# Row-maximum stage of the attention phase: zero candidates moved into the chunk-maxima buffer, two reductions replace the four-step chain, negation moved to the evacuation copy

A Trainium2 kernel in raw Bass, reviewed for correctness before it was run.

## The reference

~~~python
import numpy as np
import jax
import jax.numpy as jnp
def _softmax(x, axis=-1):
    return jax.nn.softmax(x, axis=axis)
def _gelu(x):
    return jax.nn.gelu(x, approximate=True)
def _silu(x):
    return jax.nn.silu(x)
def _sigmoid(x):
    return jax.nn.sigmoid(x)
def _layernorm(x, axis=-1, eps=1e-05):
    m = jnp.mean(x, axis=axis, keepdims=True)
    v = jnp.var(x, axis=axis, keepdims=True)
    return (x - m) / jnp.sqrt(v + eps)
def _scatter_add(tgt, idx, src, axis=0):
    return tgt.at[idx].add(src)
def _segment_sum(src, seg, n):
    return jax.ops.segment_sum(src, seg, n)
kernel_name = 'mk_recurrent_d1_jaxref_r4_f56dfe'
def setup_inputs(seed: int=0):
    np.random.seed(seed)
    _w = jnp.asarray
    def _L0_attn_setup():
        import jax, jax.numpy as jnp
        import numpy as np
        HEADS = 16
        key = jax.random.key(seed)
        ks = jax.random.split(key, 5)
        B, T, D = (2, 512, 512)
        s = 0.02
        return {'x': jax.random.normal(ks[0], (B, T, D), dtype=jnp.float32), 'Wq': jax.random.normal(ks[1], (D, D), dtype=jnp.float32) * s, 'Wk': jax.random.normal(ks[2], (D, D), dtype=jnp.float32) * s, 'Wv': jax.random.normal(ks[3], (D, D), dtype=jnp.float32) * s, 'Wo': jax.random.normal(ks[4], (D, D), dtype=jnp.float32) * s}
    _L0_attn_in = _L0_attn_setup()
    def _L0_ffn_setup():
        import jax, jax.numpy as jnp
        import numpy as np
        LN_EPS = 1e-05
        Q_EPS = 1e-05
        def ternary_quantize(w):
            scale = jnp.mean(jnp.abs(w))
            return jnp.clip(jnp.round(w / (scale + Q_EPS)), -1.0, 1.0)
        def layernorm(x, gamma, beta):
            mu = jnp.mean(x, axis=-1, keepdims=True)
            var = jnp.mean(jnp.square(x - mu), axis=-1, keepdims=True)
            return (x - mu) * jax.lax.rsqrt(var + LN_EPS) * gamma + beta
        key = jax.random.key(seed)
        k_x, k_w = jax.random.split(key)
        B, S, D_IN, D_OUT = (4, 512, 512, 512)
        x = jax.random.normal(k_x, (B, S, D_IN), dtype=jnp.float32)
        std = np.sqrt(2.0 / D_OUT).astype(np.float32)
        weight = jax.random.normal(k_w, (D_OUT, D_IN), dtype=jnp.float32) * std
        bias = jnp.zeros((D_OUT,), dtype=jnp.float32)
        ln_gamma = jnp.ones((D_IN,), dtype=jnp.float32)
        ln_beta = jnp.zeros((D_IN,), dtype=jnp.float32)
        return {'x': x, 'weight': weight, 'bias': bias, 'ln_gamma': ln_gamma, 'ln_beta': ln_beta}
    _L0_ffn_in = _L0_ffn_setup()
    _d = {'L0_attn_x': _L0_attn_in['x'], 'L0_attn_Wq': _L0_attn_in['Wq'], 'L0_attn_Wk': _L0_attn_in['Wk'], 'L0_attn_Wv': _L0_attn_in['Wv'], 'L0_attn_Wo': _L0_attn_in['Wo'], 'L0_ffn_weight': _L0_ffn_in['weight'], 'L0_ffn_bias': _L0_ffn_in['bias'], 'L0_ffn_ln_gamma': _L0_ffn_in['ln_gamma'], 'L0_ffn_ln_beta': _L0_ffn_in['ln_beta']}
    _x0 = _d['L0_attn_x']
    _d['L0_attn_x'] = jax.random.normal(jax.random.fold_in(jax.random.key(seed), 1), (2, 2048, 512), dtype=_x0.dtype)
    del _x0
    return _d
def reference(L0_attn_x, L0_attn_Wq, L0_attn_Wk, L0_attn_Wv, L0_attn_Wo, L0_ffn_weight, L0_ffn_bias, L0_ffn_ln_gamma, L0_ffn_ln_beta):
    def _L0_attn_ref(x, Wq, Wk, Wv, Wo):
        import jax, jax.numpy as jnp
        import numpy as np
        HEADS = 16
        B, T, _ = x.shape
        H = HEADS
        Dh = Wq.shape[1] // H
        q = (x @ Wq).reshape(B, T, H, Dh)
        k = (x @ Wk).reshape(B, T, H, Dh)
        v = (x @ Wv).reshape(B, T, H, Dh)
        scores = jnp.einsum('bthd,bshd->bhts', q, k)
        mask = jnp.tril(jnp.ones((T, T), dtype=scores.dtype))
        scores = scores * mask
        attn = jax.nn.softmax(scores / T ** 0.5, axis=-1)
        out = jnp.einsum('bhts,bshd->bthd', attn, v).reshape(B, T, H * Dh)
        return out @ Wo
    def _L0_ffn_ref(x, weight, bias, ln_gamma, ln_beta):
        import jax, jax.numpy as jnp
        import numpy as np
        LN_EPS = 1e-05
        Q_EPS = 1e-05
        def ternary_quantize(w):
            scale = jnp.mean(jnp.abs(w))
            return jnp.clip(jnp.round(w / (scale + Q_EPS)), -1.0, 1.0)
        def layernorm(x, gamma, beta):
            mu = jnp.mean(x, axis=-1, keepdims=True)
            var = jnp.mean(jnp.square(x - mu), axis=-1, keepdims=True)
            return (x - mu) * jax.lax.rsqrt(var + LN_EPS) * gamma + beta
        xn = layernorm(x, ln_gamma, ln_beta)
        w_q = ternary_quantize(weight)
        return jnp.einsum('bsi,oi->bso', xn, w_q) + bias
    x = L0_attn_x
    xn = _layernorm(x, axis=-1)
    s = _L0_attn_ref(xn, L0_attn_Wq, L0_attn_Wk, L0_attn_Wv, L0_attn_Wo)
    g = _silu(_L0_ffn_ref(xn, L0_ffn_weight, L0_ffn_bias, L0_ffn_ln_gamma, L0_ffn_ln_beta))
    x = x + s * g
    return x
_drawn_inputs = setup_inputs
def setup_inputs(seed=0):
    import zlib
    import numpy as np
    out = dict(_drawn_inputs(seed))
    spreads = {'L0_ffn_bias': (0.0, 0.8), 'L0_ffn_ln_gamma': (1.0, 0.6), 'L0_ffn_ln_beta': (0.0, 0.8)}
    factors = {'L0_attn_Wq': 8.0, 'L0_attn_Wk': 8.0}
    for name, (base, spread) in spreads.items():
        noise = np.random.default_rng([zlib.crc32(name.encode()), seed]).standard_normal(out[name].shape)
        drawn = base * np.exp(spread * noise) if base else spread * noise
        out[name] = jnp.asarray(drawn.astype(out[name].dtype))
    for name, factor in factors.items():
        out[name] = (out[name] * factor).astype(out[name].dtype)
    return out
~~~

## The kernel before

This version passed the check below.

Parts that the change does not touch are left out, as marked.

~~~python
from contextlib import ExitStack
import concourse.bass as bass
from concourse import mybir
F32 = mybir.dt.float32
F32R = mybir.dt.float32r
BF16 = mybir.dt.bfloat16
F16 = mybir.dt.float16
ACT = mybir.ActivationFunctionType
ALU = mybir.AluOpType
AX = mybir.AxisListType
P = 128
B, T, D, H = 2, 2048, 512, 16
DH = D // H
KT = D // P
HQ = P // DH
NQ = H // HQ
NQUAD = B * NQ
CW = 512
NCH = T // CW
CT = CW // P
NT = T // P
SCALE = float(T) ** -0.5
EPS = 1e-5
BIG = 1e30
STACK = 3 * DH
MROW = STACK
NSTEP = sum(CT * c + CT for c in range(NCH))
STEPS = [(c, j) for c in range(NCH) for j in range(CT * c + CT)]
NPAIR = HQ // 2
START = 8
GROUPS = STEPS[::2]
NG = len(GROUPS)
FIRST = [GROUPS.index((c, 0)) for c in range(NCH)]
HALF = NT // 2
RING = 4
NBS = 3
NDIAG = NCH * CT
def max_banks():
    banks = []
    for h in range(HQ):
        for i in range(NT):
            for f in range((i + 1) // CT):
                banks.append(([(h, i, f * CW, CW)], slice(h, h + 1), slice(i * CT + f, i * CT + f + 1)))
    for r in range(1, CT):
        w = r * P
        for half in range(2):
            tiles = [i for i in range(half * HALF, (half + 1) * HALF) if (i + 1) % CT == r]
            per = max(1, min(len(tiles), CW // w))
            for a in range(0, len(tiles), per):
                part = tiles[a:a + per]
                slots = [i * CT + (i + 1) // CT for i in part]
                heads = CW // (w * len(part))
                for h in range(0, HQ, heads):
                    banks.append(([(h + x, i, (i + 1) // CT * CW, w) for x in range(heads) for i in part],
                                  slice(h, h + heads), slice(slots[0], slots[-1] + 1, CT * CT + 1)))
    return banks
def diagonal(seg):
    h, tile, k0, w = seg
    return k0 + w == (tile + 1) * P
def half_of(bank):
    return bank[0][0][1] // HALF
MAXB = sorted(max_banks(), key=half_of)
NMB = len(MAXB)
NLOW = sum(half_of(bank) == 0 for bank in MAXB)
def width(s):
    c, j = STEPS[s]
    return CW - max(0, j - CT * c) * P
def on_diagonal(s):
    c, j = STEPS[s]
    return j >= CT * c
# ... lines 71 to 77 left out
OWN_STEPS = 7
TURN_LAG = 4
def step_time(s):
    return width(s) + P
OWN = NMB * sum(step_time(s) for s in range(OWN_STEPS)) // sum(step_time(s) for s in range(NSTEP))
UPFRONT = NMB - OWN
# ... lines 84 to 93 left out
ORDER = max_order()
# ... lines 95 to 103 left out
SLOTS = max_slots()
# ... lines 105 to 112 left out
ENTRIES, ENTRY = max_entries()
NUP = sum(qn < 0 for qn, _ in ENTRY)
def max_bank(n):
    return n % (2 * NBS) if n < NUP else n % NBS
def used_before(n):
# ... lines 118 to 125 left out
def build(nc, x, Wq, Wk, Wv, Wo, Wf, bias, gamma, beta, out):
    top = ExitStack()
    with top:
        def sem(name):
            return top.enter_context(nc.semaphore(name))
        def sbuf(stack, name, shape, dt):
            return stack.enter_context(nc.sbuf_tensor(name, shape, dt))
        def psum(stack, name, shape):
            return stack.enter_context(nc.psum_tensor(name, shape, F32))
        q_hi = nc.dram_tensor("q_hi", [B * D, T], F32).ap()
        q_lo = nc.dram_tensor("q_lo", [B * D, T], F32).ap()
        k_hi = nc.dram_tensor("k_hi", [B * D, T], F32).ap()
        k_lo = nc.dram_tensor("k_lo", [B * D, T], F32).ap()
        v_quad = nc.dram_tensor("v_quad", [NQUAD * P, NT * P], F32).ap()
        v_cum = nc.dram_tensor("v_cum", [B * D, T], F32).ap()
        m_rows = nc.dram_tensor("m_rows", [NQUAD * 2 * HQ, T // 2], F32).ap()
        gate = nc.dram_tensor("gate", [B * T, D], F32).ap()
        num_t = nc.dram_tensor("num_t", [B * D, T], F32).ap()
        l_rows = nc.dram_tensor("l_rows", [B * H, T], F32).ap()
        r_rows = nc.dram_tensor("r_rows", [B * H, T], F32).ap()
# ... lines 146 to 181 left out
        psW = psT[3]
        pa.close()
        pc = ExitStack()
        Qs, Ks, Vs = [], [], []
        for i in range(2):
            Qs.append(sbuf(pc, f"Qs{i}", [P, HQ, T], F32R))
            Ks.append(sbuf(pc, f"Ks{i}", [P, HQ, T], F32R))
            Vs.append(sbuf(pc, f"Vs{i}", [P, NT, P], F32))
        Pb = [sbuf(pc, f"Pb{i}", [P, HQ, CW], F32) for i in range(RING)]
        acc = [[sbuf(pc, f"acc{i}_{p}", [P, 2, CW], F32) for p in range(NPAIR)] for i in range(2)]
        cum = [sbuf(pc, f"cum{i}", [P, CW], F32) for i in range(2)]
        E = [sbuf(pc, f"E{i}", [P, CW], F32) for i in range(2)]
        later = sbuf(pc, "later", [P, CW], F16)
        tot = sbuf(pc, "tot", [P, 1], F32)
        negm = sbuf(pc, "negm", [P, CW], BF16)
        zrow = sbuf(pc, "zrow", [P, HQ, NT], F32)
        mx = sbuf(pc, "mx", [P, HQ * NT, CT], F32)
        mred = sbuf(pc, "mred", [P, HQ * NT], F32)
        mmax = sbuf(pc, "mmax", [P, HQ * NT], F32)
        mneg = sbuf(pc, "mneg", [P, 2 * HQ * NT], F32R)
        mrow = [[sbuf(pc, f"mrow{half}_{i}", [HQ * HALF, P], F32R) for i in range(2)] for half in range(2)]
        psS = [psum(pc, f"psS{i}", [P, CW]) for i in range(NBS)]
        psM = [psum(pc, f"psM{i}", [P, CW]) for i in range(NBS)]
        psO = psum(pc, "psO", [P, CW])
        psL = psum(pc, "psL", [P, CW])
        pc.close()
        pd = ExitStack()
        lr = sbuf(pd, "lr", [P, H * T // P], F32)
        wo_h = sbuf(pd, "wo_h", [P, KT, D], F32R)
        wo_l = sbuf(pd, "wo_l", [P, KT, D], F32R)
        ac = [sbuf(pd, f"ac{i}", [P, KT, CW], F32) for i in range(2)]
        rb = [sbuf(pd, f"rb{i}", [P, KT, CW], F32) for i in range(2)]
        ah = [sbuf(pd, "ah0", [P, KT, CW], F32R)]
        al = [sbuf(pd, "al0", [P, KT, CW], F32R)]
        wo_s = rb[1]
        ac += [sbuf(pd, f"ac{i}", [P, KT, CW], F32) for i in range(2, NCH)]
        rb += [sbuf(pd, f"rb{i}", [P, KT, CW], F32) for i in range(2, NCH)]
        ah.append(sbuf(pd, "ah1", [P, KT, CW], F32R))
        al.append(sbuf(pd, "al1", [P, KT, CW], F32R))
        xr = [sbuf(pd, f"xr{i}", [P, CT, D], F32) for i in range(2)]
        gr = [sbuf(pd, f"gr{i}", [P, CT, D], F32) for i in range(2)]
# ... lines 223 to 248 left out
        yf_done = sem("yf_done")
        yh_done = sem("yh_done")
        yl_done = sem("yl_done")
        hi_done = sem("hi_done")
        lo_done = sem("lo_done")
        st_out = [sem(f"st_out{i}") for i in range(4)]
        vs_done = sem("vs_done")
        vs_out = sem("vs_out")
        cs_done = sem("cs_done")
        carry_done = sem("carry_done")
        cs_out = [sem(f"cs_out{i}") for i in range(NQ)]
        zb_done = sem("zb_done")
        gs_done = sem("gs_done")
        gs_out = [sem(f"gs_out{i}") for i in range(2)]
        const_c = sem("const_c")
        FOR_MAXIMA, FOR_SCORES = 6, 8
        kq_low = [sem(f"kq_low{i}") for i in range(2)]
        kq_high = [sem(f"kq_high{i}") for i in range(2)]
        v_in = [sem(f"v_in{i}") for i in range(2)]
        cum_in = [sem(f"cum_in{i}") for i in range(2)]
        tot_in = sem("tot_in")
        M_full = sem("M_full")
        mx_done = sem("mx_done")
        mred_done = sem("mred_done")
        mneg_done = sem("mneg_done")
        mrow_done = sem("mrow_done")
        mrow_in = sem("mrow_in")
        m0_out = sem("m0_out")
        e_in = [sem(f"e_in{i}") for i in range(2)]
        S_full = sem("S_full")
        exp_done = sem("exp_done")
        pool_waited = sem("pool_waited")
        pe_waited = sem("pe_waited")
        sp_waited = sem("sp_waited")
        pv_done = sem("pv_done")
        sel_done = sem("sel_done")
        later_done = sem("later_done")
        sum_done = sem("sum_done")
        L_full = sem("L_full")
        E_done = sem("E_done")
# ... lines 289 to 315 left out
        NTU = 2 * KT
        NPU = 3 * KT + CT
        NCHUNK = B * NCH
# ... lines 319 to 347 left out
        WIDE = STEPS.index((2, 0)) * HQ
# ... lines 349 to 358 left out
        def _(sp):
# ... lines 360 to 371 left out
            def batch(b, more):
                for c in range(NCH):
# ... lines 374 to 378 left out
                    for k in range(2 * NQ):
                        hi, lo = (q_hi, q_lo) if k < NQ else (k_hi, k_lo)
                        rows = bass.ds(b * D + (k % NQ) * P, P)
                        sp.wait_ge(hi_done, n * 2 * NQ + k + 1)
                        sp.dma_start(hi[rows, cols], st_hi[k % 4][:].bitcast(F32)).then_inc(st_out[k % 4], 16)
                        sp.wait_ge(lo_done, n * 2 * NQ + k + 1)
                        sp.dma_start(lo[rows, cols], st_lo[k % 4][:].bitcast(F32)).then_inc(st_out[k % 4], 16)
                    sp.wait_ge(vs_done, (n + 1) * CT)
                    for m in range(NQ):
# ... lines 388 to 392 left out
                    for m in range(NQ):
                        sp.wait_ge(cs_done, START + n * NQ + m + 1)
                        sp.dma_start(v_cum[bass.ds(b * D + m * P, P), cols], cs[m][:]).then_inc(cs_out[m], 16)
            batches(sp, batch)
            phase_a_over(sp)
            def load_half(qn, par, half):
                cols = slice(half * T // 2, (half + 1) * T // 2)
                def heads(a):
                    return a[bass.ds(qn * P, P), cols].rearrange("(h d) t -> d h t", d=DH)
                into = (kq_low, kq_high)[half][par]
                for g, (qa, ka) in enumerate(((q_hi, k_hi), (q_lo, k_hi), (q_hi, k_lo))):
                    rows = slice(g * DH, (g + 1) * DH)
                    sp.dma_start(Qs[par][rows, :, cols].bitcast(F32), heads(qa)).then_inc(into, 16)
                    sp.dma_start(Ks[par][rows, :, cols].bitcast(F32), heads(ka)).then_inc(into, 16)
            def load_values(qn, par):
                sp.dma_start(Vs[par][:], v_quad[bass.ds(qn * P, P), :].rearrange("p (j n) -> p j n", n=P)).then_inc(v_in[par], 16)
            def store_maxima(m, half):
                e, cols = 2 * m + half, slice(half * T // 2, (half + 1) * T // 2)
                sp.wait_ge(mrow_done, START + 2 * e + 1)
                for h in range(HQ):
                    sp.dma_start(Qs[m % 2][MROW:MROW + 1, h, cols].bitcast(F32),
                                 mrow[half][0][h * HALF:(h + 1) * HALF, :].bitcast(F32)).then_inc(mrow_in, 16)
                sp.wait_ge(mrow_done, START + 2 * e + 2)
                sp.dma_start(m_rows[bass.ds(e * HQ, HQ), :].rearrange("h (i p) -> (h i) p", p=P), mrow[half][1][:].bitcast(F32)).then_inc(m0_out, 16)
            def load_chunk(m, c):
                i, cols = c % 2, slice(c * CW, (c + 1) * CW)
                sp.wait_ge(ost_out[i], START + (m * (NCH // 2) + c // 2) * 16)
                sp.dma_start(cum[i][:], v_cum[bass.ds(m * P, P), cols]).then_inc(cum_in[i], 16)
                if c == 0:
                    sp.wait_ge(sub_done, START + m * NCH)
# ... lines 423 to 427 left out
                for h in range(HQ):
                    sp.dma_start(E[i][h * DH:(h + 1) * DH, :],
                                 m_rows[bass.ds(e * HQ + h, 1), part].broadcast_to([DH, CW])).then_inc(e_in[i], 16)
            def store_chunk(qn, c):
                i, cols = c % 2, slice(c * CW, (c + 1) * CW)
                sp.wait_ge(ost_done, START + qn * NCH + c + 1).then_inc(sp_waited, 1)
                sp.dma_start(num_t[bass.ds(qn * P, P), cols], cum[i][:]).then_inc(ost_out[i], 16)
                sp.wait_ge(lst_done, START + qn * NCH + c + 1).then_inc(sp_waited, 1)
                sp.dma_start(l_rows[bass.ds(qn * HQ, HQ), cols], E[i][::DH, :]).then_inc(lst_out[i], 16)
            for half in range(2):
                load_half(0, 0, half)
# ... lines 439 to 456 left out
            def quad(qn, par, more, follows):
# ... lines 458 to 490 left out
                if qn + 2 < NQUAD:
                    sp.wait_ge(pv_done, START + qn * NSTEP + STEPS.index((NCH - 1, NT // 2)))
                    load_half(qn + 2, par, 0)
            quads(quad)
# ... lines 495 to 517 left out
        def _(pool):
# ... lines 519 to 521 left out
            g.memset(mhalf[:], -0.5).then_inc(const_a, 1)
            pool.wait_ge(const_a, 3)
            g.affine_select(out=ident[:], in_=ones[:], compare_op=ALU.is_equal, fill=0.0, base=0,
                            pattern=[[1, P]], channel_multiplier=-1).then_inc(const_a, 1)
            pool.wait_ge(const_a, 4)
            with pool.Fori(0, B) as b:
                for c in range(NCH):
                    n = b * NCH + c
                    for i in range(2):
                        pool.wait_ge(ve_done, 2 * n + i + 1)
                        g.tensor_tensor(rstd[i][:], ve[i][:], mhalf[:], ALU.pow).then_inc(rstd_done, 1)
            phase_a_over(pool)
            g.memset(mx[:], 0.0).then_inc(const_c, 1)
            pool.wait_ge(const_c, 1)
            g.memset(negm[:], 0.0).then_inc(const_c, 1)
            pool.wait_ge(const_c, 2)
            g.affine_select(out=negm[:], in_=negm[:], compare_op=ALU.is_ge, fill=-BIG, base=CW - P,
                            pattern=[[-1, CW]], channel_multiplier=1).then_inc(const_c, 1)
            pool.wait_ge(const_c, 3)
            g.memset(zrow[:], 0.0).then_inc(const_c, 1)
            pool.wait_ge(const_c, 4)
            g.affine_select(out=zrow[:], in_=zrow[:], compare_op=ALU.is_gt, fill=-BIG, base=P - 1,
                            pattern=[[0, HQ], [0, NT]], channel_multiplier=-1).then_inc(const_c, 1)
            pool.wait_ge(const_c, 5)
            g.memset(zrow[:, :, 0:NT - 1], 0.0).then_inc(const_c, 1)
            pool.wait_ge(const_c, FOR_MAXIMA)
            g.memset(Ks[0][MROW:MROW + 1, :, :].bitcast(F32), 1.0).then_inc(const_c, 1)
            pool.wait_ge(const_c, 7)
            g.memset(Ks[1][MROW:MROW + 1, :, :].bitcast(F32), 1.0).then_inc(const_c, 1)
            pool.wait_ge(const_c, FOR_SCORES)
            def quad(qn, par, more, follows):
                exps = qn * NSTEP * HQ
                def select(s):
                    c, j = STEPS[s]
                    o = (j - CT * c) * P
                    for p in range(NPAIR):
                        pool.wait_ge(exp_done, START + exps + s * HQ + 2 * p + 2).then_inc(pool_waited, 1)
                        tile = (Pb[s % RING][:, 2 * p:2 * p + 2] if j else acc[c % 2][p])[:, :, o:o + P]
                        g.affine_select(out=tile, in_=tile, compare_op=ALU.is_ge, fill=0.0, base=0,
                                        pattern=[[0, 2], [1, P]], channel_multiplier=-1).then_inc(sel_done, 1)
                def add(gr):
                    c, j = GROUPS[gr]
                    s = 2 * gr + 1
                    o = max(0, j + 1 - CT * c) * P
                    if j == 0:
                        pool.wait_ge(pv_done, START + qn * NSTEP + s)
                    for p in range(NPAIR):
                        heads, to = slice(2 * p, 2 * p + 2), acc[c % 2][p]
                        if on_diagonal(s):
                            pool.wait_ge(sel_done, START + (qn * NDIAG + diagonals_before(s)) * NPAIR + p + 1).then_inc(pool_waited, 1)
                        else:
                            pool.wait_ge(exp_done, START + exps + s * HQ + 2 * p + 2)
                        if j > 0:
                            pool.wait_ge(sum_done, START + (qn * NG + summed_before(gr, not more)) * NPAIR + p - 1)
                        g.tensor_tensor(to[:, :, o:], to[:, :, o:], Pb[s % RING][:, heads, o:], ALU.add).then_inc(sum_done, 1)
                for gr, (c, j) in enumerate(GROUPS):
                    s = 2 * gr
# ... lines 579 to 586 left out
                    if gr == FIRST[c] + (c > 0):
                        i, k = c % 2, qn * NCH + c
                        pool.wait_ge(NE_done, START + k).then_inc(pool_waited, 1)
                        g.iota(later[:], pattern=[[-1, CW]], base=T - 1 - c * CW, channel_multiplier=0,
                               allow_small_or_imprecise_dtypes=True).then_inc(later_done, 1)
                        pool.wait_ge(sub_done, START + k + 1)
                        pool.wait_ge(E_done, START + k + 1)
                        g.tensor_tensor(cum[i][:], cum[i][:], E[i][:], ALU.mult).then_inc(SE_done, 1)
                        pool.wait_ge(SE_done, START + k + 1)
                        pool.wait_ge(later_done, START + k + 1)
                        g.tensor_tensor(E[i][:], later[:], E[i][:], ALU.mult).then_inc(NE_done, 1)
            quads(quad)
            with pool.Fori(0, B) as b:
                for c in range(NCH):
                    pool.wait_ge(ac_in[c], (b + 1) * 16)
                    pool.wait_ge(r_in[c], (b + 1) * H * 16)
                    for k in range(KT):
                        g.tensor_tensor(ac[c][:, k, :], ac[c][:, k, :], rb[c][:, k, :], ALU.mult).then_inc(mul_done, 1)
        @block.scalar
        def _(act):
            a = nc.scalar
            def weight_high(i):
                act.wait_ge(w_in[i + 1], 16)
                a.copy(w_hi[i][:], w_stage[i + 1][:]).then_inc(whi_done, 1)
            weight_high(0)
            for k in range(KT):
                act.wait_ge(T_full, k + 1)
                a.copy(wf_t[:, k, :], psT[k % 2][:]).then_inc(wf_done, 1)
            def x_high(m, l, k):
                act.wait_ge(T_full, KT + m * NTU + k + 1)
                a.copy(xh[l % 2][:, k, :], psT[k % 2][:]).then_inc(xh_done, 1)
            def y_whole(m, k):
                act.wait_ge(T_full, KT + m * NTU + KT + k + 1)
                act.wait_ge(yl_done, START + m * KT + max(0, k - 1))
                a.activation(yf[k % 2][:], psT[k % 2][:], ACT.Identity, bias=bet[:, k:k + 1],
                             scale=gam[:, k:k + 1]).then_inc(yf_done, 1)
# ... lines 623 to 629 left out
            def batch(b, more):
                for c in range(NCH):
# ... lines 632 to 634 left out
                    for k in range(2 * NQ):
                        act.wait_ge(P_full, START + n * NPU + k + 1)
                        act.wait_ge(st_out[k % 4], START + (n * 2 + k // 4) * 32)
                        a.copy(st_hi[k % 4][:], psP[k % 4][:]).then_inc(hi_done, 1)
                        if k >= NQ and ahead:
                            x_high(n + 1, c + 1, k - NQ)
                    act.wait_ge(vs_out, START + n * NQ * 16)
                    act.wait_ge(V_full, START + n * NQ)
                    for j in range(CT):
                        act.wait_ge(P_full, START + n * NPU + 2 * NQ + j + 1)
                        a.copy(vs[:, j, :], psP[j % 4][:]).then_inc(vs_done, 1)
                        if ahead:
                            y_whole(n + 1, j)
                    for j in range(CT):
                        act.wait_ge(zb_done, START + n * CT + j + 1)
                        act.wait_ge(gs_out[j % 2], START + (n * (CT // 2) + j // 2) * 16)
                        a.activation(gs[j % 2][:], zb[j % 2][:], ACT.Silu).then_inc(gs_done, 1)
            batches(act, batch)
            phase_a_over(act)
            def max_rows(entries):
                for n in entries:
                    kind, m, *rest = ENTRIES[n]
                    if kind == "turn":
                        half, i = rest
                        act.wait_ge(M_full, n + 1)
                        if m > 0:
                            act.wait_ge((mrow_in, m0_out)[i], START + (2 * m + half - 1) * (HQ * 16, 16)[i])
                        a.copy(mrow[half][i][:], all_banks[max_bank(n)][0:HQ * HALF, 0:P]).then_inc(mrow_done, 1)
            max_rows(range(NUP))
            def exps(qn, s, last=False):
                c, j = STEPS[s]
                o = max(0, j - CT * c) * P
                if j == 0:
                    act.wait_ge(L_full, START + qn * NCH + c - 1)
                else:
                    act.wait_ge(pv_done, START + qn * NSTEP + s - RING + 1)
                    if s % 2:
                        act.wait_ge(sum_done, START + (qn * NG + summed_before(max(0, s // 2 - 1), last) - (s < 2)) * NPAIR)
                for h in range(HQ):
                    act.wait_ge(S_full, (qn * NSTEP + s) * HQ + h + 1)
                    a.activation(weights(s, h)[:, o:], score_bank(s * HQ + h, last)[:, o:], ACT.Exp, scale=SCALE).then_inc(exp_done, 1)
                    if s >= 2:
                        max_rows(max_share(qn, s - 2, h))
# ... lines 678 to 694 left out
            def high(n, c):
                act.wait_ge(D_full, START + (n - 1) * CT)
                for k in range(KT):
                    act.wait_ge(mul_done, START + n * KT + k + 1)
                    a.copy(ah[c % 2][:, k, :], ac[c][:, k, :]).then_inc(ah_done, 1)
            def load_xg(n, c):
                act.dma_start(xr[c % 2][:], x_v[n]).then_inc(xg_in[c % 2], 16)
# ... lines 702 to 722 left out
        def _(dve):
            v = nc.vector
            dve.wait_ge(w_in[0], 16)
            v.tensor_reduce(wabs[:], w_stage[0][:], AX.XY, ALU.add, apply_absolute_value=True).then_inc(wabs_done, 1)
            dve.wait_ge(wtot_done, 1)
            v.tensor_scalar(wsc[:, 0:1], psW[:, 0:1], 1.0 / (D * D), EPS, ALU.mult, ALU.add).then_inc(wprep, 1)
            dve.wait_ge(wprep, 1)
            v.tensor_scalar(wsc[:, 1:2], wsc[:, 0:1], 0.5, None, ALU.mult).then_inc(wprep, 1)
            v.tensor_scalar(wsc[:, 2:3], wsc[:, 0:1], -0.5, None, ALU.mult).then_inc(wprep, 1)
            dve.wait_ge(wprep, 3)
            v.tensor_scalar(zn[:], w_stage[0][:], wsc[:, 2:3], None, ALU.is_lt).then_inc(wprep, 1)
            dve.wait_ge(wprep, 4)
            for k in range(KT):
                v.scalar_tensor_tensor(out=vs[:, k, :], in0=w_stage[0][:, k, :], scalar=wsc[:, 1:2], in1=zn[:, k, :],
                                       op0=ALU.is_gt, op1=ALU.subtract).then_inc(tern_done, 1)
            dve.wait_ge(tern_done, KT)
            def weight_low(i):
                dve.wait_ge(whi_done, i + 1)
                v.tensor_tensor(w_lo[i][:], w_stage[i + 1][:], w_hi[i][:].bitcast(F32), ALU.subtract).then_inc(wlo_done, 1)
            def layernorm(n, i, src, dst, done, free):
# ... lines 743 to 748 left out
                dve.wait_ge(ln_own, own + 2 * CT)
                v.tensor_scalar(ve[i][:], mv[i][:, :, 1], EPS, None, ALU.add).then_inc(ve_done, 1)
                dve.wait_ge(rstd_done, 2 * n + i + 1)
                dve.wait_ge(T_full, free)
# ... lines 753 to 783 left out
            def batch(b, more):
                for c in range(NCH):
# ... lines 786 to 805 left out
                    for j in range(CT):
                        dve.wait_ge(P_full, START + n * NPU + 3 * KT + j + 1)
                        dve.wait_ge(gs_done, START + n * CT + max(0, j - 1))
                        v.tensor_tensor(zb[j % 2][:], psP[j % 4][:], bias_b[:], ALU.add).then_inc(zb_done, 1)
                    for m in range(NQ):
# ... lines 811 to 818 left out
            batches(dve, batch)
            phase_a_over(dve)
            dve.wait_ge(const_c, FOR_MAXIMA)
            def maxima(entries):
                flat = mx[:].rearrange("p (h t) c -> p h (t c)", h=HQ)
                for n in entries:
                    kind, m, *rest = ENTRIES[n]
                    if kind == "bank":
                        segs, heads, slots = MAXB[rest[0]]
                        w, ns, nh = segs[0][3], len(segs), heads.stop - heads.start
                        dve.wait_ge(M_full, n + 1)
                        bank = all_banks[max_bank(n)]
                        if diagonal(segs[0]):
                            for z, (h, tile, k0, _) in enumerate(segs):
                                part = bank[:, z * w:(z + 1) * w]
                                slot = tile * CT + k0 // CW
                                ins = v.tensor_tensor_reduce(out=part, in0=part, in1=negm[:, CW - w:], scale=1.0, scalar=-3e38,
                                                             op0=ALU.add, op1=ALU.max, accum_out=flat[:, h, slot:slot + 1])
                        else:
                            ins = v.tensor_reduce(flat[:, heads, slots], bank[:, 0:ns * w].rearrange("p (a b c) -> p a b c", a=nh, c=w),
                                                  AX.X, ALU.max)
                        ins.then_inc(mx_done, 1)
                        if rest[0] in (NLOW - 1, NMB - 1):
                            row_maxima(m, int(rest[0] == NMB - 1))
            def row_maxima(m, half):
                e, tiles, cols = 2 * m + half, slice(half * HALF, (half + 1) * HALF), slice(half * HQ * HALF, (half + 1) * HQ * HALF)
                at = 2 * half * HQ * HALF
                dve.wait_ge(mx_done, START + m * NMB + (NMB if half else NLOW))
                v.tensor_reduce(mred[:, cols].rearrange("p (h t) -> p h t", h=HQ),
                                mx[:].rearrange("p (h t) c -> p h t c", h=HQ)[:, :, tiles, :], AX.X, ALU.max).then_inc(mred_done, 1)
                dve.wait_ge(mred_done, 2 * e + 1)
                v.tensor_tensor(mmax[:, cols].rearrange("p (h t) -> p h t", h=HQ), mred[:, cols].rearrange("p (h t) -> p h t", h=HQ),
                                zrow[:, :, tiles], ALU.max).then_inc(mred_done, 1)
                dve.wait_ge(mred_done, 2 * e + 2)
                v.tensor_scalar(mneg[:, at:at + HQ * HALF], mmax[:, cols], -1.0, None, ALU.mult).then_inc(mneg_done, 1)
                v.tensor_scalar(mneg[:, at + HQ * HALF:at + 2 * HQ * HALF], mmax[:, cols], 0.0, -1.0, ALU.max, ALU.mult).then_inc(mneg_done, 1)
            def reciprocals(b):
                dve.wait_ge(lr_in, (b + 1) * 16)
                v.reciprocal(lr[:], lr[:]).then_inc(lrec_done, 1)
            maxima(range(NUP))
            def numerators(qn, c):
                i, k = c % 2, qn * NCH + c
                dve.wait_ge(pv_done, START + qn * NSTEP + last_step[c] + 1)
                dve.wait_ge(SE_done, START + k + 1)
                v.tensor_tensor(cum[i][:], psO[:], cum[i][:], ALU.add).then_inc(ost_done, 1)
            def denominators(qn, c):
                i, k = c % 2, qn * NCH + c
                dve.wait_ge(L_full, START + k + 1)
                dve.wait_ge(NE_done, START + k + 1)
                v.tensor_tensor(E[i][:], psL[:], E[i][:], ALU.add).then_inc(lst_done, 1)
            def quad(qn, par, more, follows):
# ... lines 870 to 892 left out
            def batch(b, more):
                for c in range(NCH):
# ... lines 895 to 901 left out
                    for j in range(CT):
                        dve.wait_ge(D_full, START + n * CT + j + 1)
                        v.tensor_tensor(sg[j % 2][:], psD[4 * (c % 2) + j][:], gr[c % 2][:, j, :], ALU.mult).then_inc(sg_done, 1)
                        dve.wait_ge(sg_done, START + n * CT + j + 1)
                        v.tensor_tensor(oo[c % 2][:, j, :], sg[j % 2][:], xr[c % 2][:, j, :], ALU.add).then_inc(oo_done, 1)
            batches(dve, batch)
        @block.tensor
        def _(pe):
# ... lines 910 to 920 left out
            pe.wait_ge(wf_done, KT)
            def transposes(bank, src, at, full):
                for j in range(CT):
                    ins = t.transpose(psT[bank][:, j * P:(j + 1) * P], src[:, j, at * P:(at + 1) * P], ident[:])
# ... lines 925 to 943 left out
            def batch(b, more):
                for c in range(NCH):
                    n = b * NCH + c
                    X, XL, Y, YL = xh[c % 2], xl[c % 2], yh[c % 2], yl[c % 2]
                    ahead = more or c < NCH - 1
                    pe.wait_ge(xl_done, (n + 1) * KT)
                    for i in range(2):
                        for m in range(NQ):
# ... lines 952 to 957 left out
                            for a, (w, xx) in enumerate(parts):
                                if a != 1:
                                    pe.wait_ge((whi_done, None, wlo_done)[a], i + 1)
                                for k in range(KT):
                                    ins = t.matmul(psP[m][:], w[:, k, cols], xx[:, k, :], start=(a + k == 0),
# ... lines 963 to 966 left out
                    for j in range(CT):
# ... lines 968 to 970 left out
                        for a, (xx, w) in enumerate(parts):
                            if a != 1:
                                pe.wait_ge((whi_done, None, wlo_done)[a], 3)
                            for k in range(KT):
                                ins = t.matmul(psP[j][:], xx[:, k, cols], w[:, k, :], start=(a + k == 0),
# ... lines 976 to 980 left out
                    for j in range(CT):
                        pe.wait_ge(vs_done, n * CT + j + 1)
                        cols = slice(j * P, (j + 1) * P)
                        for a, yy in enumerate((Y, YL)):
                            for k in range(KT):
                                ins = t.matmul(psP[j][:], yy[:, k, cols], wf_t[:, k, :], start=(a + k == 0),
                                               stop=(a == 1 and k == KT - 1))
                        ins.then_inc(P_full, 1)
                    for m in range(NQ):
                        pe.wait_ge(cs_done, START + n * NQ + m - 1)
                        transposes(2 + m % 2, vs, m, V_full)
            batches(pe, batch)
            phase_a_over(pe)
            pe.wait_ge(const_c, FOR_MAXIMA)
            def max_scores(entries):
                for n in entries:
                    kind, m, *rest = ENTRIES[n]
                    bank, before = all_banks[max_bank(n)], used_before(n)
                    if before is not None and ENTRIES[before][0] == "bank":
                        pe.wait_ge(mx_done, START + banks_upto(before))
                    elif before is not None:
                        pe.wait_ge(mrow_done, START + turns_upto(before))
                    if kind == "turn":
                        half, i = rest
                        at = (2 * half + i) * HQ * HALF
                        pe.wait_ge(mneg_done, 2 * (2 * m + half) + i + 1).then_inc(pe_waited, 1)
                        t.transpose(bank[0:HQ * HALF, 0:P], mneg[:, at:at + HQ * HALF].bitcast(F32), ident[:]).then_inc(M_full, 1)
                        continue
                    Q, K, (segs, _, _) = Qs[m % 2], Ks[m % 2], MAXB[rest[0]]
                    if rest[0] == 0:
                        pe.wait_ge(kq_low[m % 2], (m // 2 + 1) * 96)
                    if rest[0] == NLOW:
                        pe.wait_ge(kq_high[m % 2], (m // 2 + 1) * 96)
                    for z, (h, tile, k0, w) in enumerate(segs):
                        ins = t.matmul(bank[:, z * w:(z + 1) * w], Q[0:STACK, h, tile * P:(tile + 1) * P],
                                       K[0:STACK, h, k0:k0 + w], start=(z == 0), stop=(z == len(segs) - 1), skip_group_check=True)
                    ins.then_inc(M_full, 1)
            max_scores(range(NUP))
            pe.wait_ge(const_c, FOR_SCORES)
            def scores(qn, par, s, h, last=False):
                c, j = STEPS[s]
                o = max(0, j - CT * c) * P
                n = s * HQ + h
                if j == 0 and h == 0 and c % 2 == 0:
                    pe.wait_ge(mrow_in, START + (2 * qn + c // 2 + 1) * HQ * 16)
                if last and WIDE <= n < WIDE + NBS:
                    pe.wait_ge(mrow_done, START + 4 * NQUAD)
                elif last and n >= WIDE:
                    pe.wait_ge(exp_done, START + qn * NSTEP * HQ + n - len(all_banks) + 1)
                elif n >= NBS:
                    pe.wait_ge(exp_done, START + qn * NSTEP * HQ + n - NBS + 1)
# ... lines 1032 to 1040 left out
            def quad(qn, par, more, follows):
                V = Vs[par]
# ... lines 1043 to 1065 left out
                def row_sums(qn, c, final):
# ... lines 1067 to 1071 left out
                    ins.then_inc(L_full, 1)
                def run(s, ahead, slots):
                    for h in range(HQ):
                        if ahead:
# ... lines 1076 to 1113 left out
_INS = ["L0_attn_x", "L0_attn_Wq", "L0_attn_Wk", "L0_attn_Wv", "L0_attn_Wo", "L0_ffn_weight", "L0_ffn_bias",
        "L0_ffn_ln_gamma", "L0_ffn_ln_beta"]
def kernel(**inputs):
# ... lines 1117 to 1121 left out
    for name in _INS:
        a = np.ascontiguousarray(inputs[name])
        arrays[f"in_{name}"] = a
        args.append(nc.dram_tensor(f"in_{name}", a.shape, mybir.dt.from_np(a.dtype), kind="ExternalInput").ap())
    out = nc.dram_tensor("out_0", (B, T, D), F32, kind="ExternalOutput").ap()
# ... lines 1127 to 1130 left out
~~~

## The change

The reference multiplies scores by the causal mask, so every row except the last also has zero among its softmax candidates. The change gives each (head, tile) two more slots in `mx`. One holds zero, or -BIG for the last row, and the other always holds zero. Both shift vectors then come from one `tensor_reduce` each, over 5 and 6 slots. `zrow`, `mred`, `mmax` and the waits between them go away, and the minus sign is applied by ScalarE as it copies the transposed maxima out of PSUM.

~~~diff
--- before.py
+++ after.py
@@ -34,26 +34,27 @@
 HALF = NT // 2
 RING = 4
 NBS = 3
 NDIAG = NCH * CT
+MXC = CT + 2
 def max_banks():
     banks = []
     for h in range(HQ):
         for i in range(NT):
             for f in range((i + 1) // CT):
-                banks.append(([(h, i, f * CW, CW)], slice(h, h + 1), slice(i * CT + f, i * CT + f + 1)))
+                banks.append(([(h, i, f * CW, CW)], slice(h, h + 1), slice(i * MXC + f, i * MXC + f + 1)))
     for r in range(1, CT):
         w = r * P
         for half in range(2):
             tiles = [i for i in range(half * HALF, (half + 1) * HALF) if (i + 1) % CT == r]
             per = max(1, min(len(tiles), CW // w))
             for a in range(0, len(tiles), per):
                 part = tiles[a:a + per]
-                slots = [i * CT + (i + 1) // CT for i in part]
+                slots = [i * MXC + (i + 1) // CT for i in part]
                 heads = CW // (w * len(part))
                 for h in range(0, HQ, heads):
                     banks.append(([(h + x, i, (i + 1) // CT * CW, w) for x in range(heads) for i in part],
-                                  slice(h, h + heads), slice(slots[0], slots[-1] + 1, CT * CT + 1)))
+                                  slice(h, h + heads), slice(slots[0], slots[-1] + 1, CT * MXC + 1)))
     return banks
 def diagonal(seg):
     h, tile, k0, w = seg
     return k0 + w == (tile + 1) * P
@@ -193,13 +194,10 @@
         E = [sbuf(pc, f"E{i}", [P, CW], F32) for i in range(2)]
         later = sbuf(pc, "later", [P, CW], F16)
         tot = sbuf(pc, "tot", [P, 1], F32)
         negm = sbuf(pc, "negm", [P, CW], BF16)
-        zrow = sbuf(pc, "zrow", [P, HQ, NT], F32)
-        mx = sbuf(pc, "mx", [P, HQ * NT, CT], F32)
-        mred = sbuf(pc, "mred", [P, HQ * NT], F32)
-        mmax = sbuf(pc, "mmax", [P, HQ * NT], F32)
-        mneg = sbuf(pc, "mneg", [P, 2 * HQ * NT], F32R)
+        mx = sbuf(pc, "mx", [P, HQ * NT, MXC], F32)
+        mtop = sbuf(pc, "mtop", [P, 2 * HQ * NT], F32)
         mrow = [[sbuf(pc, f"mrow{half}_{i}", [HQ * HALF, P], F32R) for i in range(2)] for half in range(2)]
         psS = [psum(pc, f"psS{i}", [P, CW]) for i in range(NBS)]
         psM = [psum(pc, f"psM{i}", [P, CW]) for i in range(NBS)]
         psO = psum(pc, "psO", [P, CW])
@@ -260,18 +258,17 @@
         zb_done = sem("zb_done")
         gs_done = sem("gs_done")
         gs_out = [sem(f"gs_out{i}") for i in range(2)]
         const_c = sem("const_c")
-        FOR_MAXIMA, FOR_SCORES = 6, 8
+        FOR_MAXIMA, FOR_SCORES = 4, 6
         kq_low = [sem(f"kq_low{i}") for i in range(2)]
         kq_high = [sem(f"kq_high{i}") for i in range(2)]
         v_in = [sem(f"v_in{i}") for i in range(2)]
         cum_in = [sem(f"cum_in{i}") for i in range(2)]
         tot_in = sem("tot_in")
         M_full = sem("M_full")
         mx_done = sem("mx_done")
-        mred_done = sem("mred_done")
-        mneg_done = sem("mneg_done")
+        mtop_done = sem("mtop_done")
         mrow_done = sem("mrow_done")
         mrow_in = sem("mrow_in")
         m0_out = sem("m0_out")
         e_in = [sem(f"e_in{i}") for i in range(2)]
@@ -537,17 +534,14 @@
             pool.wait_ge(const_c, 2)
             g.affine_select(out=negm[:], in_=negm[:], compare_op=ALU.is_ge, fill=-BIG, base=CW - P,
                             pattern=[[-1, CW]], channel_multiplier=1).then_inc(const_c, 1)
             pool.wait_ge(const_c, 3)
-            g.memset(zrow[:], 0.0).then_inc(const_c, 1)
-            pool.wait_ge(const_c, 4)
-            g.affine_select(out=zrow[:], in_=zrow[:], compare_op=ALU.is_gt, fill=-BIG, base=P - 1,
-                            pattern=[[0, HQ], [0, NT]], channel_multiplier=-1).then_inc(const_c, 1)
-            pool.wait_ge(const_c, 5)
-            g.memset(zrow[:, :, 0:NT - 1], 0.0).then_inc(const_c, 1)
+            masks_none = mx[:].rearrange("p (h t) c -> p h t c", h=HQ)[:, :, NT - 1, CT]
+            g.affine_select(out=masks_none, in_=masks_none, compare_op=ALU.is_gt, fill=-BIG, base=P - 1,
+                            pattern=[[0, HQ]], channel_multiplier=-1).then_inc(const_c, 1)
             pool.wait_ge(const_c, FOR_MAXIMA)
             g.memset(Ks[0][MROW:MROW + 1, :, :].bitcast(F32), 1.0).then_inc(const_c, 1)
-            pool.wait_ge(const_c, 7)
+            pool.wait_ge(const_c, 5)
             g.memset(Ks[1][MROW:MROW + 1, :, :].bitcast(F32), 1.0).then_inc(const_c, 1)
             pool.wait_ge(const_c, FOR_SCORES)
             def quad(qn, par, more, follows):
                 exps = qn * NSTEP * HQ
@@ -658,9 +652,9 @@
                         half, i = rest
                         act.wait_ge(M_full, n + 1)
                         if m > 0:
                             act.wait_ge((mrow_in, m0_out)[i], START + (2 * m + half - 1) * (HQ * 16, 16)[i])
-                        a.copy(mrow[half][i][:], all_banks[max_bank(n)][0:HQ * HALF, 0:P]).then_inc(mrow_done, 1)
+                        a.mul(mrow[half][i][:], all_banks[max_bank(n)][0:HQ * HALF, 0:P], -1.0).then_inc(mrow_done, 1)
             max_rows(range(NUP))
             def exps(qn, s, last=False):
                 c, j = STEPS[s]
                 o = max(0, j - CT * c) * P
@@ -830,9 +824,9 @@
                         bank = all_banks[max_bank(n)]
                         if diagonal(segs[0]):
                             for z, (h, tile, k0, _) in enumerate(segs):
                                 part = bank[:, z * w:(z + 1) * w]
-                                slot = tile * CT + k0 // CW
+                                slot = tile * MXC + k0 // CW
                                 ins = v.tensor_tensor_reduce(out=part, in0=part, in1=negm[:, CW - w:], scale=1.0, scalar=-3e38,
                                                              op0=ALU.add, op1=ALU.max, accum_out=flat[:, h, slot:slot + 1])
                         else:
                             ins = v.tensor_reduce(flat[:, heads, slots], bank[:, 0:ns * w].rearrange("p (a b c) -> p a b c", a=nh, c=w),
@@ -840,19 +834,15 @@
                         ins.then_inc(mx_done, 1)
                         if rest[0] in (NLOW - 1, NMB - 1):
                             row_maxima(m, int(rest[0] == NMB - 1))
             def row_maxima(m, half):
-                e, tiles, cols = 2 * m + half, slice(half * HALF, (half + 1) * HALF), slice(half * HQ * HALF, (half + 1) * HQ * HALF)
+                tiles = slice(half * HALF, (half + 1) * HALF)
                 at = 2 * half * HQ * HALF
                 dve.wait_ge(mx_done, START + m * NMB + (NMB if half else NLOW))
-                v.tensor_reduce(mred[:, cols].rearrange("p (h t) -> p h t", h=HQ),
-                                mx[:].rearrange("p (h t) c -> p h t c", h=HQ)[:, :, tiles, :], AX.X, ALU.max).then_inc(mred_done, 1)
-                dve.wait_ge(mred_done, 2 * e + 1)
-                v.tensor_tensor(mmax[:, cols].rearrange("p (h t) -> p h t", h=HQ), mred[:, cols].rearrange("p (h t) -> p h t", h=HQ),
-                                zrow[:, :, tiles], ALU.max).then_inc(mred_done, 1)
-                dve.wait_ge(mred_done, 2 * e + 2)
-                v.tensor_scalar(mneg[:, at:at + HQ * HALF], mmax[:, cols], -1.0, None, ALU.mult).then_inc(mneg_done, 1)
-                v.tensor_scalar(mneg[:, at + HQ * HALF:at + 2 * HQ * HALF], mmax[:, cols], 0.0, -1.0, ALU.max, ALU.mult).then_inc(mneg_done, 1)
+                slots = mx[:].rearrange("p (h t) c -> p h t c", h=HQ)[:, :, tiles, :]
+                for i in range(2):
+                    top = mtop[:, at + i * HQ * HALF:at + (i + 1) * HQ * HALF].rearrange("p (h t) -> p h t", h=HQ)
+                    v.tensor_reduce(top, slots[:, :, :, 0:CT + 1 + i], AX.X, ALU.max).then_inc(mtop_done, 1)
             def reciprocals(b):
                 dve.wait_ge(lr_in, (b + 1) * 16)
                 v.reciprocal(lr[:], lr[:]).then_inc(lrec_done, 1)
             maxima(range(NUP))
@@ -1002,10 +992,10 @@
                         pe.wait_ge(mrow_done, START + turns_upto(before))
                     if kind == "turn":
                         half, i = rest
                         at = (2 * half + i) * HQ * HALF
-                        pe.wait_ge(mneg_done, 2 * (2 * m + half) + i + 1).then_inc(pe_waited, 1)
-                        t.transpose(bank[0:HQ * HALF, 0:P], mneg[:, at:at + HQ * HALF].bitcast(F32), ident[:]).then_inc(M_full, 1)
+                        pe.wait_ge(mtop_done, 2 * (2 * m + half) + i + 1).then_inc(pe_waited, 1)
+                        t.transpose(bank[0:HQ * HALF, 0:P], mtop[:, at:at + HQ * HALF], ident[:]).then_inc(M_full, 1)
                         continue
                     Q, K, (segs, _, _) = Qs[m % 2], Ks[m % 2], MAXB[rest[0]]
                     if rest[0] == 0:
                         pe.wait_ge(kq_low[m % 2], (m // 2 + 1) * 96)
~~~

## The check

The check is the build for the chip, then a run in the instruction-level simulator with its race detector on. The run must end, and the outputs must be finite and agree with the reference within bounds. The ways it can end:

A. it passes
B. a data race: two accesses to the same memory (SBUF, PSUM or DRAM) that nothing orders, a PSUM bank conflict among them
C. a semaphore race: a wait that different increments can meet, or an increment or clear that is not ordered with a wait and can change what the wait sees
D. deadlock or hang: instructions wait on each other for ever, whether the build finds the cycle, the simulator stops, or the run times out
E. NaN or inf turns up in an output or on the way
F. wrong values: finite, but they differ from the reference by more than the check allows
G. a read of memory that was never written or still holds another tile's data, or an access out of bounds
H. the build refuses the kernel: no space, an operand or instruction that the hardware rules do not allow, or a check of the builder such as low-precision accumulation
I. the chip stops the program with an error

## The review, before the run

Constants: CT=4, MXC=6, HQ=4, NT=16, HALF=8, so HQ*HALF=32.

**Slot indices.** `flat` merges `(t c)` with c=6.
- Full-chunk banks use `i * MXC + f`, and the diagonal path uses `tile * MXC + k0 // CW`. The chunk index is at most 3, so slots 4 and 5 are never overwritten by a maximum.
- The remainder stride `CT * MXC + 1` = 25 is four tiles plus one chunk, which is correct. Every remainder bank is diagonal (k0+w equals (tile+1)*P), so only the per-segment slot is really used there.
- Unwritten chunk slots exist only for tiles 0 to 11. They stay at zero, and zero is a valid candidate for those rows.

**Slot 4.** `masks_none` is `[:, :, NT - 1, CT]`, shape [P, 4], matching `pattern=[[0, HQ]]`. The test 127 - p > 0 fails only at p=127, so only row T-1 gets -BIG.
- The reduction over `0:5` equals the old max(mred, zrow). The reduction over `0:6` equals the old clamp at zero.
- No -BIG survives into `mtop`, because all four chunk slots of tile 15 are written.

**`const_c` counts.** The increments are mx memset 1, negm memset 2, negm select 3, masks_none 4, Ks[0] 5, Ks[1] 6. FOR_MAXIMA=4 and FOR_SCORES=6 agree, and the literal wait became 5. The select on `mx` follows its memset through the chain. DVE waits for 4 before its first access.

**`mtop_done` counts.** There are two increments per (m, half), in order, from DVE only. PE waits for `2 * (2 * m + half) + i + 1`. At m=7, half=1, i=1 this is 32, which is the total.

**Removed DVE waits: the place that deserves the least trust.** The old wait on `mred_done` also let the read of `mx` finish before DVE wrote `mx` again.
- Read after write is still closed by `dve.wait_ge(mx_done, START + m * NMB + ...)`. The Trainium skill's VectorE page says a same-engine read after write needs such a semaphore. The two new reductions do not read each other's output, so no wait is needed between them.
- For writes after the read, the next entries touch the other half's tiles, which are disjoint bytes. Interleaved heads do make the bounding ranges overlap. The passing version already relied on byte-accurate tracking: `load_half(qn + 2, par, 0)` refills low columns of every head while PE still reads high columns.
- The same half is rewritten only in quad m+1. By then the chain is DVE reduction, `mtop_done`, PE turn, `M_full`, and DVE's `wait_ge(M_full, n + 1)`.

**`mtop` reuse.** The regions start at 0, 32, 64 and 96 of 128 columns. The next write to a region follows the PE transpose through the same `M_full` chain that protected `mneg`.

**Transpose and negation.** `mtop` is F32 and needs no bitcast; the previous operand was bitcast to F32 anyway. Column order (h, t) is unchanged, so `mrow[half][0][h * HALF:(h + 1) * HALF, :]` still picks head h.
- `a.mul(..., -1.0)` writes F32R from PSUM, as the copy did, so rounding now happens there. Both `mrow` variants round the same F32 value identically, so the score shift and the E factor stay consistent for positive maxima. Rounding is symmetric under the sign.
- `mrow_done` counts and the `mrow_in`/`m0_out` waits are untouched.

**Operands and space.** The reduction input has free steps 96, 6 and 1 with counts 4, 8 and 5 or 6, the same rank as before.
- SBUF falls from 2304 to 2048 bytes per partition for these buffers, and one semaphore goes.
- Phase D buffers that can be counted reach roughly 165 KB, while `mx` and its successors sit beyond 200 KB, so no new overlay arises.
- The local name `top` in `row_maxima` does not disturb the outer stack.

**Progress.** PE's turn depends only on DVE reductions that follow already issued banks. The dependency graph lost edges and gained none.

**Remaining doubt.** A left-out line could still name a removed buffer or semaphore, or the detector could be stricter about same-engine reuse. Nothing shown points to either.

Chances: A 93%, B 2%, C 1%, D 1%, E 0.5%, F 1%, G 0.5%, H 1%, I 0%.

Forecast: A

## The result

The version passed the check. It also gave the right result on a Trainium2 chip.

## Which parts matter

Each of these was run through the same check:

- the change without its part at lines 662 to 834 (from `a.copy(mrow[half][i][:], all_banks[max_bank(n)][0:HQ * HALF, 0:P]).the`) of the kernel before: gave wrong values ("output 0 (2, 2048, 512): relative error 2.657e-02 (under 2e-2 is asked for); farthest at (0, 276, 276): 7.77747106552124 for 2.012814521789551")

## Why

**Slot stride.** `mx` now has `MXC = CT + 2` = 6 slots per (head, tile). Three places turn a tile into an index of the flattened slots: the full-chunk slice, the remainder slice and `slot = tile * MXC + k0 // CW`. The last serves every diagonal segment, and every remainder bank is diagonal. The chunk index is at most 3, so the zero candidates in slots 4 and 5 are not overwritten.

The run with a part left out decides that this group of edits is needed. It put back two lines together, the `a.copy` and `slot = tile * CT + k0 // CW`, and gave wrong but finite values.

The old stride against a row of six accounts for the place of the error. Tile 4 has chunk index 1, so its maximum goes to 4*4 + 1 = 17, which is 2*6 + 5: slot 5 of tile 2. By the same count, tile 7 goes to 29 (slot 5 of tile 4) and tile 14 to 59 (slot 5 of tile 9). Slot 5 enters only the second reduction, `0:CT + 1 + i` with i = 1. In those tiles the shift put into the scores and the one used for E can then differ, and the masked zeros get another weight than the real scores. The reported farthest element is in row 276, and 276 = 2*128 + 20 lies in tile 2. Other tiles receive a wrong maximum too, but in both reductions alike. A common shift cancels in a softmax unless the exponential leaves its range.

**Negation.** `a.mul(..., -1.0)` must stand in for the minus sign of the two `tensor_scalar` steps that are gone; the clamp at zero in the second of them is now slot 5. It applies to both turns. The left-out run does not isolate it. By reading, both rows unnegated would still be a common shift, so the sign alone might not show at these inputs; that was not run.

**The last row.** `masks_none` is slot `CT` of tile `NT - 1`, one element per head. The test on base `P - 1` with multiplier -1 fails only at partition 127. So only row T-1 loses the zero candidate of the first reduction, and its four chunk slots all hold real maxima, so -BIG never wins. Taking slot CT + 1 instead would leave -BIG out of the first reduction and let zero compete in that row (not run).

**Constant counts.** Pool increments `const_c` to 4 before `pool.wait_ge(const_c, FOR_MAXIMA)`, then to 5 and 6. The literal 7 became 5. Had it stayed, Pool would wait for 7 with only its own later increments left to raise the count, and would stop for good (not run). The select on `mx` comes after its memset through the same chain, and DVE waits for 4 first.

**Reads of `mx`.** Both reductions follow `dve.wait_ge(mx_done, START + m * NMB + (NMB if half else NLOW))`, so all maxima of that half have landed. Neither reads the other's output, and `mred` and `mmax`, whose reads the two dropped waits on `mred_done` ordered, no longer exist. The first of those waits also held DVE until the read of `mx` was done. Without it, banks of the other half write other tiles, hence other bytes, and the same half is rewritten one quad later, behind the hand-over below.

**Hand-over to PE.** Each (m, half) increments `mtop_done` twice in order, and PE waits for `2 * (2 * m + half) + i + 1`, at most 32 of 32. The four column regions of `mtop` start at 0, 32, 64 and 96, as in `mneg`. Reuse one quad later is ordered through `M_full`; `max_entries`, which fixes the entry order, is left out, but the race detector accepted the result.

**Not settled.** No run separates the two restored lines or removes a single wait. The code that forms E is among the lines left out.

## On a chip

This version also gave the right result on a Trainium2 chip, so what stays open is timing that one run may not meet. The Trainium skill's VectorE page says that a VectorE instruction that reads what the one before it wrote, with no semaphore between them, can read stale data on silicon; here the code's wait on `mx_done` before the reductions is that semaphore for their reads of `mx`.

## The review in hindsight

The forecast was right. The step that the left-out run bears on is the slot count: "the diagonal path uses `tile * MXC + k0 // CW`. The chunk index is at most 3, so slots 4 and 5 are never overwritten by a maximum." The left-out run put the old stride back, together with the plain copy, and the values went wrong, farthest in a row of tile 2, where the old stride drops tile 4's maximum into slot 5.

The review gave its least trust to the removed DVE waits and closed them with the `mx_done` wait, the disjoint tiles and the `M_full` chain. The passing run agrees, though no run tested those waits alone.

One thing it could have added is why slot 5 is the sensitive one: it enters only one of the two reductions. It checked that nothing overwrites the slot, which was enough.

## What to carry to other kernels

When a buffer's inner row grows, list every expression that turns an outer index into a flat one and recompute each with numbers. Here one group of edits that held such a stride, left out, moved the answer past the bound without any NaN or race report. When two results are drawn from overlapping slices of one buffer and must agree, check the slots that only one of them reads.
